# A change to a kernel

A Trainium2 kernel in raw Bass. Each change is traced through the code before it is run; then its result is given, and at the end why.

## The inputs

The reference program's inputs, by name, type and shape:

~~~text
L0_attn_x: float32 [2, 1024, 128]
L0_attn_Wq: float32 [128, 128]
L0_attn_Wk: float32 [128, 128]
L0_attn_Wv: float32 [128, 128]
L0_attn_Wo: float32 [128, 128]
L0_attn_lambda_q1: float32 [4]
L0_attn_lambda_k1: float32 [4]
L0_attn_lambda_q2: float32 [4]
L0_attn_lambda_k2: float32 [4]
L0_attn_subln_g: float32 [8]
L0_ffn_ln_w: float32 [128]
L0_ffn_Wg: float32 [128, 8]
L0_ffn_bg: float32 [8]
L0_ffn_W1a: float32 [8, 128, 512]
L0_ffn_b1a: float32 [8, 512]
L0_ffn_W1b: float32 [8, 128, 512]
L0_ffn_b1b: float32 [8, 512]
L0_ffn_W2: float32 [8, 512, 128]
L0_ffn_b2: float32 [8, 128]
L1_attn_attention_mask: int32 [4, 256]
L1_attn_ln_attn_g: float32 [128]
L1_attn_ln_attn_b: float32 [128]
L1_attn_Wq: float32 [128, 128]
L1_attn_bq: float32 [128]
L1_attn_Wk: float32 [128, 128]
L1_attn_bk: float32 [128]
L1_attn_Wv: float32 [128, 128]
L1_attn_bv: float32 [128]
L1_attn_ln_conv_g: float32 [128]
L1_attn_ln_conv_b: float32 [128]
L1_attn_conv_w: float32 [128, 32, 4]
L1_attn_conv_b: float32 [128]
L1_attn_ln_boom_g: float32 [128]
L1_attn_ln_boom_b: float32 [128]
L1_attn_Wb: float32 [512, 128]
L1_attn_bb: float32 [512]
L1_attn_Wu: float32 [128, 512]
L1_attn_bu: float32 [128]
L1_ffn_router_w: float32 [128, 16]
L1_ffn_router_b: float32 [16]
L1_ffn_w_gate: float32 [16, 128, 176]
L1_ffn_w_up: float32 [16, 128, 176]
L1_ffn_w_down: float32 [16, 176, 128]
L1_ffn_sw_gate: float32 [128, 176]
L1_ffn_sw_up: float32 [128, 176]
L1_ffn_sw_down: float32 [176, 128]
~~~

## The kernel

This version passes the check below. Parts that the changes do not touch are left out, as marked.

~~~python
import math
from contextlib import ExitStack
import concourse.bass as bass
from concourse import mybir
F32 = mybir.dt.float32
BF16 = mybir.dt.bfloat16
I32 = mybir.dt.int32
U32 = mybir.dt.uint32
ALU = mybir.AluOpType
ACT = mybir.ActivationFunctionType
AX = mybir.AxisListType.X
P = 128
NB, S = 2, 1024
N = NB * S
NT = N // P
QT = S // P
C = 512
NC = N // C
TPC = C // P
NH, HD = 16, 4
VD = 2 * HD + 1
NG = NB * 8
GB = 3
# ... lines 24 to 28 left out
FAR = 1 << 20
EPS_FFN = 1.1920928955078125e-07
OUT_POS = 5
CREDIT = 3
STEPS = 16
MAX_PER_STEP = (3, 2, 2, 2, 3, 2, 2, 2, 3, 2, 2, 2, 3, 2, 0, 0)
# ... lines 35 to 45 stand in the diff
R_N = R_SUBLN + 1
IN_V = 16 * (4 + 1 + 2 + 1 + 10)
def build(nc, a, out):
    with ExitStack() as ctx:
        program(nc, ctx, a, out)
def program(nc, ctx, a, out):
    def sb(name, shape, dt=F32):
        return ctx.enter_context(nc.sbuf_tensor(name, shape, dt))
    def sem(name):
        return ctx.enter_context(nc.semaphore(name))
    ident = sb("ident", [P, P])
    identb = sb("identb", [P, P], BF16)
    eps5 = sb("eps5", [P, 1])
# ... lines 59 to 64 stand in the diff
    mv = sb("mv", [P, NT, 2])
    std = sb("std", [P, NT])
    rstd = sb("rstd", [P, NT])
# ... lines 68 to 84 left out
    rw = sb("rw", [P, E1])
    rbb = sb("rbb", [P, E1])
    rev1 = sb("rev1", [P, E1])
# ... lines 88 to 96 stand in the diff
        wq2 = sa("wq2", [P, 4, P])
        cosT = sa("cosT", [P, S])
        sinT = sa("sinT", [P, S])
        ra = sa("ra", [P, 2, C])
        rb = sa("rb", [P, 2, C])
        parts = sa("parts", [P, 2, 3, N], BF16)
        ones_rows = sa("ones_rows", [NG * 4, 2, S], BF16)
        KM = [sa(f"KM{u}", [P, 4, S], BF16) for u in range(GB)]
        QG = [sa(f"QG{u}", [P, S], BF16) for u in range(GB)]
        Q2 = [sa(f"Q2{u}", [P, S], BF16) for u in range(GB)]
        VG = [sa(f"VG{u}", [P, QT, 2, VD]) for u in range(GB)]
        V = sa("V", [P, QT, NB * NH, VD])
        E = [sa(f"E{u}", [P, 4, C]) for u in range(3)]
        mx = [sa(f"mx{u}", [P, QT, 4]) for u in range(GB)]
        TM = sa("TM", [P, QT, 4, RH], BF16)
        PVs = sa("PVs", [P, S])
# ... lines 113 to 116 left out
    La = sb("La", [P, NT, E1])
    Lb = sb("Lb", [P, NT, E1])
    oh = sb("oh", [P, 2, NT, E1])
    top = sb("top", [P, 8, NT])
    WE = sb("WE", [P, NT, E0])
    WET = sb("WET", [E0, N])
# ... lines 123 to 127 left out
    gs = sb("gs", [P, 2, C])
    G = sb("G", [P, 2, 4, C])
    HT = sb("HT", [P, NB, S + 3])
    QF = sb("QF", [P, N])
    KF = sb("KF", [P, N])
    VF = sb("VF", [P, N])
# ... lines 134 to 139 left out
    invp = sb("invp", [P, S])
    onesS = sb("onesS", [P, S])
    onesb = sb("onesb", [P, P], BF16)
    selb = sb("selb", [P, E1, NT], BF16)
# ... lines 144 to 163 stand in the diff
    BK = [SM[0][:, 0:C], SM[0][:, C:2 * C], SM[1][:, 0:C], SM[1][:, C:2 * C],
# ... lines 165 to 172 stand in the diff
    dve_step = sem("dve_step")
    act_step = sem("act_step")
# ... lines 175 to 202 left out
    cwm_ready = sem("cwm_ready")
    up_ready, gelu_done = sem("up_ready"), sem("gelu_done")
# ... lines 205 to 217 stand in the diff
            self.eng, self.s, self.n = eng, s, 0
        def __call__(self, ins):
# ... lines 220 to 222 left out
    def use(g, pos):
        return 33 + 34 * g + pos
    @block.sync
    def _(sp):
        for t in range(0, NT, 4):
            sp.dma_start(X[:, t:t + 4, :],
                         a["x"].rearrange("b (t p) d -> p (b t) d", p=P)[:, t:t + 4, :]).then_inc(in_x, 16)
        sp.dma_start(ident[:], a["ident"]).then_inc(in_x, 16)
        for j, n in enumerate(("Wq", "Wk", "Wv", "Wo")):
# ... lines 232 to 234 left out
        for j, n in enumerate(("lq1", "lk1", "lq2", "lk2")):
            sp.dma_start(lamv[:, j, :], a[n].partition_broadcast(P)).then_inc(in_v, 16)
        sp.dma_start(VR[R_SUBLN:R_SUBLN + 1, :].rearrange("o (h d) -> o h d", h=NH),
                     a["subln_g"].partition_broadcast(NH).unsqueeze(0)).then_inc(in_v, 16)
# ... lines 239 to 241 left out
        for r, n in ((R_BQKV, "bq"), (R_BQKV + 1, "bk"), (R_BQKV + 2, "bv"), (R_GB, "ln_conv_g"),
                     (R_GB + 1, "ln_conv_b"), (R_GB + 2, "ln_attn_g"), (R_GB + 3, "ln_attn_b"),
                     (R_GB + 4, "ln_boom_g"), (R_GB + 5, "ln_boom_b"), (R_LNW, "ln_w")):
            sp.dma_start(VR[r:r + 1, :], a[n].unsqueeze(0)).then_inc(in_v, 16)
# ... lines 246 to 263 left out
        def load_group(u, g):
            sp.dma_start(QG[u][:], qrows[bass.ds(g, 1)].rearrange("g a r t -> (g a r) t")).then_inc(kq_loaded[u], 16)
            for aa in range(4):
                sp.dma_start(KM[u][RH * aa:RH * (aa + 1), aa, :],
                             krows[bass.ds(g, 1), aa].rearrange("g r t -> (g r) t")).then_inc(kq_loaded[u], 16)
# ... lines 269 to 280 left out
        for j, n in enumerate(("mWq", "mWk", "mWv")):
            sp.dma_start(w3[:, j, :], a[n]).then_inc(in_mix, 16)
        sp.dma_start(wb[:], a["Wb"].rearrange("(f p) d -> p f d", p=P)).then_inc(in_mix, 16)
        sp.dma_start(wu[:], a["Wu"].rearrange("d (f p) -> d f p", p=P)).then_inc(in_mix, 16)
# ... lines 285 to 300 stand in the diff
                load_group(u, i * GB + (GB + u))
        sp.wait_ge(pv_step, (NG - GB) * STEPS + CREDIT)
# ... lines 303 to 305 left out
        def load_expert0(u, e):
            sp.dma_start(w1a[:, u, :], a["W1a"][bass.ds(e, 1)].rearrange("e d f -> (e d) f")).then_inc(w0_loaded[u], 16)
            sp.dma_start(w1b[:, u, :], a["W1b"][bass.ds(e, 1)].rearrange("e d f -> (e d) f")).then_inc(w0_loaded[u], 16)
            sp.dma_start(w2[:, u, :, :],
                         a["W2"][bass.ds(e, 1)].rearrange("e (f p) d -> p (e f) d", p=P)).then_inc(w0_loaded[u], 16)
        for u in range(2):
            load_expert0(u, u)
        with sp.Fori(0, E0 // 2 - 1) as i:
# ... lines 314 to 344 stand in the diff
            sp.dma_start(ov[:, t:t + 4, :], XS[:, t:t + 4, :]).then_inc(stored, 16)
        sp.wait_ge(stored, 16 * NT // 4)
    @block.gpsimd
    def _(pool):
# ... lines 349 to 357 left out
        with pool.Fori(0, (NG - 1 - GB) // GB) as i:
            for u in range(GB):
                pool.wait_ge(pv_step, (i * GB + u) * STEPS + (STEPS + CREDIT))
                pool.tensor_copy(VG[u][:], V[:, :, bass.ds(2 * (i * GB + (GB + u)), 2), :]).then_inc(vg_ready, 1)
# ... lines 362 to 364 left out
        with pool.Fori(0, E0 // 2) as i:
            for u in range(2):
                pool.wait_ge(acc_done, i * 8 + (4 * u + 1))
# ... lines 368 to 388 stand in the diff
        pe.wait_ge(in_x, 16 * 5)
        for c in range(NC):
            for k in range(TPC):
                ins = pe.transpose(BK[c][:, P * k:P * (k + 1)], X[:, TPC * c + k, :], ident[:])
            ins.then_inc(xT_ready, 1)
        pe.wait_ge(in_v, IN_V)
        pe.transpose(BK[7][:, 0:R_N], VR[:], ident[0:R_N, 0:R_N]).then_inc(vec_ready, 1)
# ... lines 396 to 398 left out
        pe.sem_inc(pv_step, CREDIT)
        for j in range(2 * NC):
# ... lines 401 to 403 left out
            for y in range(2):
                ins = pe.matmul(BK[2 * (j % 4) + y], wq2[:, 2 * w + y, :], XT[:, C * c:C * (c + 1)],
# ... lines 406 to 414 left out
        def max_scores(v, k, pos, g):
            qt, aa = divmod(k, 4)
            slot = (1 + pos) % 2
            pe.wait_ge(s_taken, use(g, pos) + 1)
# ... lines 419 to 422 left out
        def max_rows(g, pos):
            slot = (1 + pos) % 2
            pe.wait_ge(tm_ready, g + 2)
            pe.wait_ge(s_taken, use(g, pos) + 1)
# ... lines 427 to 430 left out
        def turn_outputs(g, pos, phase):
            slot = (1 + pos) % 2
            pe.wait_ge(pv_evac, 2 * g + 1)
            pe.wait_ge(s_taken, use(phase, pos) + 1)
# ... lines 435 to 437 left out
        def group(g, u, round_, last):
            v = (u + 1) % GB
            pos = 0
# ... lines 441 to 443 left out
            def scores(s, aa):
# ... lines 445 to 448 left out
                pe.matmul(ST[(u + s + aa) % 3][:], KM[u][:, aa, P * kt:P * (kt + 1)],
                          Q2[u][:, C * half:C * (half + 1)], start=True, stop=True).then_inc(st_ready, 1)
# ... lines 451 to 461 left out
            for s in range(STEPS):
# ... lines 463 to 468 left out
                if todo:
                    max_scores(v, k, pos, g)
                    k, pos, todo = k + 1, pos + 1, todo - 1
# ... lines 472 to 474 left out
                while todo:
                    max_scores(v, k, pos, g)
                    k, pos, todo = k + 1, pos + 1, todo - 1
# ... lines 478 to 522 left out
        pe.sem_inc(y_ready, 2)
# ... lines 524 to 559 left out
        for c in range(NC):
            for k in range(TPC):
                t = TPC * c + k
                for tap in range(4):
                    lo = P * (t % QT) + tap
# ... lines 565 to 568 left out
        for j in range(3 * NC):
# ... lines 570 to 575 left out
            pe.matmul(BK[4 + j % 4], w3t[:, w, :], XT[:, C * c:C * (c + 1)], start=True, stop=True).then_inc(qkv_ready, 1)
        for c in range(NC):
            pe.wait_ge(pool_done, c // 2 + 1)
            for k in range(TPC):
                t = TPC * c + k
                ins = pe.transpose(BK[c][:, P * k:P * (k + 1)], QF[:, P * t:P * (t + 1)], ident[:])
            ins.then_inc(mo_ready, 1)
        turn(4, lambda t: XS[:, t, :], 4)
        for c in range(NC):
            pe.wait_ge(fm_ready, 5 * NC)
            for f in range(4):
                j = 4 * c + f
                pe.wait_ge(gelu_done, max(j - 3, 0))
                pe.matmul(BK[j % 4], wbt[:, f, :], XT[:, C * c:C * (c + 1)], start=True, stop=True).then_inc(up_ready, 1)
            pe.wait_ge(gelu_done, 4 * c + 4)
            for k in range(TPC):
                for f in range(4):
                    ins = pe.matmul(BK[4 + c][:, P * k:P * (k + 1)], G[:, c % 2, f, P * k:P * (k + 1)], wut[:, f, :],
# ... lines 594 to 658 stand in the diff
        for c in range(NC):
            act.wait_ge(xT_ready, c + 1)
            act.copy(XT[:, C * c:C * (c + 1)], BK[c]).then_inc(xT_copied, 1)
        act.wait_ge(vec_ready, 1)
        act.copy(VC[:], BK[7][:, 0:R_N]).then_inc(vec_copied, 1)
# ... lines 664 to 666 left out
        for c in range(NC):
            act.wait_ge(v_ready, c + 1)
# ... lines 669 to 678 stand in the diff
        def group(g, u, last):
            for s in range(STEPS):
# ... lines 681 to 690 left out
        with act.Fori(0, (NG - 1) // GB) as i:
# ... lines 692 to 695 left out
        def turned(r, dst, scale=None, shift=None, bank0=0):
            for c in range(NC):
                act.wait_ge(tr_ready, NC * r + c + 1)
                if scale is None:
# ... lines 700 to 716 left out
        act.activation(rden[:, 0:NT * NH], rden[:, NT * NH:2 * NT * NH], ACT.Sqrt, bias=eps5[:],
                       scale=1.0 / (2 * HD)).then_inc(std_ready, 1)
# ... lines 719 to 724 left out
        act.activation(top[:, 5, :], top[:, 4, :], ACT.Exp).then_inc(r0_exp, 1)
        for c in range(NC):
            act.wait_ge(wet_ready, c + 1)
            act.copy(WET[:, C * c:C * (c + 1)], BK[c][0:E0, :]).then_inc(wet_taken, 1)
# ... lines 729 to 738 left out
        for bank, dst, n in ((4, cwt, 4), (5, w3t, 3), (6, wbt, 4), (7, wut, 4)):
            act.copy(dst[:].rearrange("p j d -> p (j d)"), BK[bank][:, 0:P * n]).then_inc(tw_taken, 1)
# ... lines 741 to 743 left out
        turned(2, lambda c: HT[:, c // 2, 3 + C * (c % 2):3 + C * (c % 2 + 1)], VC[:, R_GB + 0:R_GB + 1], VC[:, R_GB + 1:R_GB + 2])
        deviation(mv[:, :, 1], eps5[:])
        turned(3, xt, VC[:, R_GB + 2:R_GB + 3], VC[:, R_GB + 3:R_GB + 4])
        for j in range(3 * NC):
            c, w = divmod(j, 3)
            act.wait_ge(qkv_ready, j + 1)
            act.activation((QF, KF, VF)[w][:, C * c:C * (c + 1)], BK[4 + j % 4], ACT.Identity,
# ... lines 751 to 753 left out
        for c in range(NC):
            if c >= 2:
                act.wait_ge(mo_ready, 4 * NC + c - 1)
            for f in range(4):
                j = 4 * c + f
                act.wait_ge(up_ready, j + 1)
# ... lines 760 to 792 stand in the diff
        dve.wait_ge(in_w, 16 * 4)
        dve.wait_ge(in_x, 16 * 5)
        dve.tensor_copy(identb[:], ident[:])
        for w in range(2):
# ... lines 797 to 799 left out
            scale = HD ** -0.5 if w == 0 else 1.0
            dve.tensor_scalar(dst, src, scale, None, ALU.mult)
            s5 = src.rearrange("p g a (h t) -> p g a h t", t=2)
            d5 = swp.rearrange("p g a (h t) -> p g a h t", t=2)
            for t in range(2):
                for aa in range(4):
                    ins = dve.tensor_scalar(d5[:, :, aa, :, t], s5[:, :, aa, :, 1 - t], scale, None, ALU.mult)
# ... lines 807 to 809 left out
        for j in range(2):
            dve.tensor_tensor(lamp[:, j, :], lamv[:, 2 * j, :], lamv[:, 2 * j + 1, :], ALU.mult)
        chain(dve.tensor_scalar(gfac[:], VC[:, R_SUBLN:R_SUBLN + 1], 1.0 - LAMBDA_INIT, None, ALU.mult))
        dve.reduce_sum(lams[:, 0:2], lamp[:], AX).then_inc(lam_sum, 1)
# ... lines 814 to 834 left out
        dve.sem_inc(s_taken, 2)
        def take_max(v, k, pos, g):
            qt, aa = divmod(k, 4)
            dve.wait_ge(s_ready, use(g, pos) + 1)
            dve.reduce_max(mx[v][:, qt, aa:aa + 1], SM[(1 + pos) % 2][:], AX).then_inc(s_taken, 1)
        def take_rows(g, v, pos):
            dve.wait_ge(s_taken, use(g, pos) + 2)
            dve.tensor_scalar(TM[:, :, :, 0], mx[v][:], -1.0, None, ALU.mult).then_inc(m_hi, 1)
            dve.wait_ge(m_hi, g + 2)
            dve.scalar_tensor_tensor(TM[:, :, :, 1], mx[v][:], -1.0, TM[:, :, :, 0],
                                     ALU.mult, ALU.subtract).then_inc(tm_ready, 1)
            dve.wait_ge(s_ready, use(g, pos) + 1)
            dve.tensor_tensor(Q2[v][:], SM[(1 + pos) % 2][:], QG[v][:], ALU.add).then_inc(s_taken, 1)
        def take_outputs(g, pos, phase):
            dve.wait_ge(s_ready, use(phase, pos) + 1)
# ... lines 850 to 852 left out
        def group(g, u):
            v, k, pos = (u + 1) % GB, 0, 0
            for s in range(STEPS):
# ... lines 856 to 858 left out
                for _ in range(MAX_PER_STEP[s]):
                    take_max(v, k, pos, g)
                    k, pos = k + 1, pos + 1
# ... lines 862 to 890 left out
        dve.reduce_sum(rden[:, NT * NH:2 * NT * NH], sq, AX).then_inc(var_ready, 1)
# ... lines 892 to 895 left out
        dve.sem_inc(tok_ready, NC)
        calls = [1]
        def norm_stats(src, rms=None):
# ... lines 899 to 906 left out
            else:
                chain(ins)
                chain(dve.tensor_tensor(rms, mv[:, :, 0], mv[:, :, 0], ALU.mult))
                dve.tensor_tensor(rms, rms, mv[:, :, 1], ALU.add).then_inc(var_ready, 1)
# ... lines 911 to 927 left out
        def row(v_, n=NT):
            return v_.unsqueeze(1).to_broadcast([P, n, v_.shape[-1]])
# ... lines 930 to 953 left out
        dve.tensor_tensor(top[:, 4, :], top[:, 2, :], top[:, 0, :], ALU.subtract).then_inc(top_diff, 1)
# ... lines 955 to 960 left out
        dve.tensor_tensor(WE[:], La[:, :, 0:E0], Lb[:, :, 0:E0], ALU.add).then_inc(we_ready, 1)
        add_out(X, X, 1)
        dve.sem_inc(g_done, 2)
        dve.sem_inc(acc_done, 5)
        with dve.Fori(0, E0 // 2) as i:
            def gate0(u, c, f):
# ... lines 967 to 970 left out
                dve.scalar_tensor_tensor(G[:, c % 2, f, :], BK[2 * (j % 2) + 1], VC[:, bass.ds(8 * i + (R_B1B + 4 * u + f), 1)],
                                         gs[:, j % 2, :], ALU.add, ALU.mult).then_inc(g_done, 1)
# ... lines 973 to 1000 left out
        normalise(X, X)
        norm_stats(X)
        normalise(XS, X, tok_ready)
        chain(dve.tensor_tensor(X0[:], X[:], row(rows[:, 0, :]), ALU.add))
        add_out(X0, X0, 2)
        norm_stats(X0)
        normalise(XS, X0, tok_ready)
        for b in range(NB):
            r = slice(S * b, S * (b + 1))
            dve.wait_ge(qkv_taken, 6 * (b + 1))
            chain(dve.tensor_tensor_scan(TMP[:, r], onesS[:], QF[:, r], 0.0, ALU.mult, ALU.add))
            chain(dve.tensor_tensor(TMP[:, r], TMP[:, r], invp[:], ALU.mult))
            chain(dve.tensor_tensor(TMP[:, r], TMP[:, r], KF[:, r], ALU.mult))
            chain(dve.tensor_tensor_scan(QF[:, r], onesS[:], TMP[:, r], 0.0, ALU.mult, ALU.add))
            chain(dve.tensor_tensor(QF[:, r], QF[:, r], invp[:], ALU.mult))
            dve.tensor_tensor(QF[:, r], QF[:, r], VF[:, r], ALU.mult).then_inc(pool_done, 1)
        add_out(X0, X0, 3, 0)
        norm_stats(X0)
        normalise(XS, X0, tok_ready)
        chain(dve.tensor_tensor(X[:], X[:], X0[:], ALU.add))
        chain(dve.tensor_tensor(X[:], X[:], row(rows[:, 1, :]), ALU.add))
# ... lines 1022 to 1028 stand in the diff
        dve.tensor_tensor(La[:], La[:], each(top[:, 0, :], E1), ALU.subtract).then_inc(prob_sub, 1)
        dve.wait_ge(prob_exp, 1)
        chain(dve.reduce_sum(top[:, 1, :], Lb[:], AX))
        chain(dve.reciprocal(top[:, 2, :], top[:, 1, :]))
        chain(dve.tensor_tensor(La[:], Lb[:], each(top[:, 2, :], E1), ALU.mult))
        top2(La[:], rev1[:], prod[:], Lb[:], E1)
        chain(dve.tensor_tensor(self_[:].rearrange("p e t -> p t e"), oh[:, 0], oh[:, 1], ALU.add))
        chain(dve.tensor_tensor_scan(cumf[:].rearrange("p e t -> p (e t)"), seg[:],
                                     self_[:].rearrange("p e t -> p (e t)"), 0.0, ALU.mult, ALU.add))
        dve.tensor_copy(selb[:], self_[:])
        dve.tensor_copy(ltrib[:], ltri[:])
        dve.tensor_tensor(cumb[:], cumf[:], self_[:], ALU.subtract).then_inc(sel_ready, 1)
# ... lines 1041 to 1100 stand in the diff
    "x": "L0_attn_x", "Wq": "L0_attn_Wq", "Wk": "L0_attn_Wk", "Wv": "L0_attn_Wv", "Wo": "L0_attn_Wo",
    "lq1": "L0_attn_lambda_q1", "lk1": "L0_attn_lambda_k1", "lq2": "L0_attn_lambda_q2", "lk2": "L0_attn_lambda_k2",
    "subln_g": "L0_attn_subln_g", "ln_w": "L0_ffn_ln_w", "Wg": "L0_ffn_Wg", "bg": "L0_ffn_bg",
# ... lines 1104 to 1109 left out
    "router_w": "L1_ffn_router_w", "router_b": "L1_ffn_router_b", "w_gate": "L1_ffn_w_gate",
    "w_up": "L1_ffn_w_up", "w_down": "L1_ffn_w_down", "sw_gate": "L1_ffn_sw_gate", "sw_up": "L1_ffn_sw_up",
    "sw_down": "L1_ffn_sw_down",
}
def _constants(np):
    f = np.float32
    d = np.arange(P) % HD
    freq = f(1.0) / f(0.0001) ** (f(2.0) * np.arange(HD // 2, dtype=f) / f(HD))
    angle = np.arange(S, dtype=f)[None, :] * freq[d // 2][:, None]
    sign = np.where(d % 2 == 0, f(-1.0), f(1.0))[:, None]
    return {
        "ident": np.eye(P, dtype=f),
        "cos": np.cos(angle.astype(np.float64)).astype(f),
# ... lines 1123 to 1129 stand in the diff
    }
def kernel(**inputs):
# ... lines 1132 to 1138 left out
    for name, v in {**given, **_constants(_np)}.items():
        arrays[f"in_{name}"] = v
        aps[name] = nc.dram_tensor(f"in_{name}", v.shape, _mybir.dt.from_np(v.dtype), kind="ExternalInput").ap()
    out = nc.dram_tensor("out", (NB, S, P), F32, kind="ExternalOutput").ap()
# ... lines 1143 to 1145 left out
~~~

## The check

Each version is built for the chip and then run in the instruction-level simulator with its race detector on. The run must end, and the outputs must be finite and agree with the reference within bounds. A version can fail by a data race, a semaphore race, a deadlock, NaN or inf, wrong values, a read of memory that it has not written, or a refusal by the build. The simulator fills memory that was never written with NaN and refuses most reads of bytes that still belong to an earlier tile.

## Change 1, to the kernel above

~~~diff
--- before.py
+++ after.py
@@ -35,11 +35,16 @@
 OUT_STEP = 2
 E0, F0 = 8, 512
 E1, F1 = 16, 176
-F1B = F1 - P
+FT = F1 // 2
 CAP = 320
-SLOTS = E1 * CAP
-CAPT = (CAP + P - 1) // P
-CAPR = CAP - (CAPT - 1) * P
+CR = 3
+CP = -(-CAP // CR)
+CAPN = CP * CR
+CAPS = CR * P
+SLOTS = E1 * CAPS
+RW = P + 2
+EB = 4
+ZEROED = 2 * N // S + 1
 R_B1A, R_B1B, R_BB, R_BQKV = 0, 4 * E0, 8 * E0, 8 * E0 + 4
 R_GB = R_BQKV + 3
 R_LNW, R_SUBLN = R_GB + 6, R_GB + 7
@@ -59,6 +64,7 @@
     epsf = sb("epsf", [P, 1])
     X = sb("X", [P, NT, P])
     XS = sb("XS", [P, NT, P])
+    empty = XS[:].rearrange("p t d -> p (t d)")[:, 0:CR * RW]
     XT = sb("XT", [P, N])
     TMP = sb("TMP", [P, N])
     stats = sb("stats", [P, NT, 6])
@@ -88,9 +94,10 @@
     base1 = sb("base1", [P, E1])
     seg = sb("seg", [P, E1 * NT])
     ltri = sb("ltri", [P, P])
+    rowid = sb("rowid", [P, NT, 2])
     ltrib = sb("ltrib", [P, P], BF16)
     swg = sb("swg", [P, 2, F1])
-    swd = sb("swd", [P, 2, P])
+    swd = sb("swd", [FT, 2, P])
     with ExitStack() as first:
         def sa(name, shape, dt=F32):
             return first.enter_context(nc.sbuf_tensor(name, shape, dt))
@@ -144,20 +151,20 @@
     cumb = sb("cumb", [P, E1, NT], BF16)
     self_ = sb("self_", [P, E1, NT])
     cumf = sb("cumf", [P, E1, NT])
-    posx = sb("posx", [P, 3, NT, E1])
+    posx = sb("posx", [P, 2, NT, E1])
     prod = sb("prod", [P, NT, E1])
-    idx = sb("idx", [P, 2, NT, 2], I32)
-    fidx = sb("fidx", [P, 6, NT])
-    wts = sb("wts", [P, 2, NT])
-    wg1 = sb("wg1", [P, 2, 2, F1])
-    wd1 = sb("wd1", [P, 2, 2, P])
-    XE = sb("XE", [P, 2, CAPT, P])
-    XET = sb("XET", [P, 2, CAP])
-    HS = sb("HS", [P, 2, C])
-    H = sb("H", [P, 2, 2, C])
-    YE = sb("YE", [P, 2, CAPT, P])
-    YG = sb("YG", [P, NT, 2, P])
-    zero_rows = sb("zero_rows", [P, SLOTS // P // 5 * P])
+    idx = sb("idx", [P, NT, 2], I32)
+    fidx = sb("fidx", [P, 2, NT])
+    XI = sb("XI", [P, NT, 2, RW])
+    wg1 = sb("wg1", [P, EB, 2, F1])
+    wd1 = sb("wd1", [FT, EB, 2, P])
+    XE = VF[:, 0:EB * CR * RW].rearrange("p (b r w) -> p b r w", b=EB, r=CR)
+    XET = sb("XET", [P, EB, CR, CP])
+    oid = sb("oid", [P, EB, CR], I32)
+    HS = sb("HS", [FT, 2, C])
+    H = sb("H", [FT, 2, 2, C])
+    YE = KF[:, 0:EB * CR * P].rearrange("p (b r d) -> p b r d", b=EB, r=CR)
+    YG = G[:].rearrange("p u f c -> p (u f c)").rearrange("p (t k d) -> p t k d", k=2, d=P)
     SM = [ctx.enter_context(nc.psum_tensor(f"SM{i}", [P, 2 * C], F32)) for i in range(2)]
     ST = [ctx.enter_context(nc.psum_tensor(f"ST{i}", [P, C], F32)) for i in range(3)]
     PV = ctx.enter_context(nc.psum_tensor("PVp", [P, C], F32))
@@ -165,8 +172,8 @@
           ST[0][:, :], ST[1][:, :], ST[2][:, :], PV[:, :]]
     qrows = nc.dram_tensor("qrows", [NG, 4, RH, S], BF16, kind="Internal").ap()
     krows = nc.dram_tensor("krows", [NG, 4, RH, S], BF16, kind="Internal").ap()
-    xslots = nc.dram_tensor("xslots", [SLOTS, P], F32, kind="Internal").ap()
-    yslots = nc.dram_tensor("yslots", [SLOTS, P], F32, kind="Internal").ap()
+    xslots = nc.dram_tensor("xslots", [SLOTS, RW], F32, kind="Internal").ap()
+    orows = nc.dram_tensor("orows", [2 * N, P], F32, kind="Internal").ap()
     in_x, in_w, in_tab, in_v, in_ffn, in_mix, in_moe = (sem(n) for n in (
         "in_x", "in_w", "in_tab", "in_v", "in_ffn", "in_mix", "in_moe"))
     const_set = sem("const_set")
@@ -205,13 +212,16 @@
     lg_ready, prob_exp, prob_sub = sem("lg_ready"), sem("prob_exp"), sem("prob_sub")
     sel_ready, pos_ready = sem("sel_ready"), sem("pos_ready")
     idx_ready, scattered, zeroed = sem("idx_ready"), sem("scattered"), sem("zeroed")
-    w1_loaded = [sem(f"w1_loaded{u}") for u in range(2)]
+    w1_loaded = [sem(f"w1_loaded{u}") for u in range(EB)]
+    y_scattered = [sem(f"y_scattered{u}") for u in range(EB)]
+    xi_ready, rows_weighed = sem("xi_ready"), sem("rows_weighed")
+    yg_loaded = [sem(f"yg_loaded{c}") for c in range(NC)]
     xe_ready, xe_taken = sem("xe_ready"), sem("xe_taken")
     qkv_ready, qkv_taken, pool_done = sem("qkv_ready"), sem("qkv_taken"), sem("pool_done")
     gu_ready, h_silu, h_done = sem("gu_ready"), sem("h_silu"), sem("h_done")
     ye_ready, ye_taken = sem("ye_ready"), sem("ye_taken")
-    y_stored = [sem(f"y_stored{u}") for u in range(2)]
-    gathered, result_ready, stored = sem("gathered"), sem("result_ready"), sem("stored")
+    shared_ready, shared_taken = sem("shared_ready"), sem("shared_taken")
+    result_ready, stored = sem("result_ready"), sem("stored")
     block = ctx.enter_context(nc.Block())
     class Chain:
         def __init__(self, eng, s):
@@ -285,16 +295,18 @@
         sp.dma_start(rows[:, 0, :], a["conv_b"].partition_broadcast(P)).then_inc(in_mix, 16)
         sp.dma_start(rows[:, 1, :], a["bu"].partition_broadcast(P)).then_inc(in_mix, 16)
         sp.dma_start(rw[:], a["router_w"]).then_inc(in_moe, 16)
+        sp.dma_start(rowid[:], a["rowid"]).then_inc(in_moe, 16)
         for dst, n in ((rbb[:], "router_b"), (rev1[:], "rev1"), (base1[:], "base1"), (seg[:], "seg")):
             sp.dma_start(dst, a[n].partition_broadcast(P)).then_inc(in_moe, 16)
         sp.dma_start(ltri[:], a["ltri"]).then_inc(in_moe, 16)
         sp.dma_start(swg[:, 0, :], a["sw_gate"]).then_inc(in_moe, 16)
         sp.dma_start(swg[:, 1, :], a["sw_up"]).then_inc(in_moe, 16)
-        sp.dma_start(swd[:, 0, :], a["sw_down"][0:P]).then_inc(in_moe, 16)
-        sp.dma_start(swd[0:F1B, 1, :], a["sw_down"][P:F1]).then_inc(in_moe, 16)
-        for j in range(SLOTS // S):
-            sp.dma_start(xslots[S * j:S * (j + 1)].rearrange("(p r) d -> p (r d)", p=P),
-                         PVs[:]).then_inc(zeroed, 16)
+        sp.dma_start(swd[:], a["sw_down"].rearrange("(f p) d -> p f d", p=FT)).then_inc(in_moe, 16)
+        flat = orows.rearrange("r d -> (r d)").rearrange("(p c) -> p c", p=P)
+        for lo in range(0, 2 * N, S):
+            sp.dma_start(flat[:, lo:lo + S], PVs[:]).then_inc(zeroed, 16)
+        sp.dma_start(xslots.rearrange("(e p r) d -> p e (r d)", e=E1, p=P),
+                     empty.unsqueeze(1).to_broadcast([P, E1, CR * RW])).then_inc(zeroed, 16)
         with sp.Fori(0, (NG - 1 - GB) // GB) as i:
             for u in range(GB):
                 sp.wait_ge(pv_step, (i * GB + u) * STEPS + (STEPS + CREDIT))
@@ -314,31 +326,31 @@
             for u in range(2):
                 sp.wait_ge(y_ready, 8 * i + (4 * u + 6))
                 load_expert0(u, 2 * i + (u + 2))
+        def load_weights1(b, e):
+            sp.dma_start(wg1[:, b, 0, :], a["w_gate"][bass.ds(e, 1)].rearrange("e d f -> (e d) f")).then_inc(w1_loaded[b], 16)
+            sp.dma_start(wg1[:, b, 1, :], a["w_up"][bass.ds(e, 1)].rearrange("e d f -> (e d) f")).then_inc(w1_loaded[b], 16)
+            sp.dma_start(wd1[:, b, :, :],
+                         a["w_down"][bass.ds(e, 1)].rearrange("e (f p) d -> p (e f) d", p=FT)).then_inc(w1_loaded[b], 16)
+        def load_slots1(b, e):
+            xr = xslots.rearrange("(e p r) d -> e p (r d)", e=E1, p=P)[bass.ds(e, 1), 0:CP]
+            sp.dma_start(XE[0:CP, b, :, :].rearrange("p r d -> p (r d)"),
+                         xr.rearrange("e p c -> (e p) c")).then_inc(w1_loaded[b], 16)
+        for b in range(EB):
+            load_weights1(b, b)
         sp.wait_ge(scattered, 16 * 2 * NT)
-        def load_expert1(u, e):
-            sp.dma_start(wg1[:, u, 0, :], a["w_gate"][bass.ds(e, 1)].rearrange("e d f -> (e d) f")).then_inc(w1_loaded[u], 16)
-            sp.dma_start(wg1[:, u, 1, :], a["w_up"][bass.ds(e, 1)].rearrange("e d f -> (e d) f")).then_inc(w1_loaded[u], 16)
-            wd = a["w_down"][bass.ds(e, 1)].rearrange("e f d -> (e f) d")
-            sp.dma_start(wd1[:, u, 0, :], wd[0:P, :]).then_inc(w1_loaded[u], 16)
-            sp.dma_start(wd1[0:F1B, u, 1, :], wd[P:F1, :]).then_inc(w1_loaded[u], 16)
-            xr = xslots.rearrange("(e c) d -> e c d", e=E1)[bass.ds(e, 1)].rearrange("e c d -> (e c) d")
-            sp.dma_start(XE[:, u, 0:2, :], xr[0:2 * P, :].rearrange("(c p) d -> p c d", p=P)).then_inc(w1_loaded[u], 16)
-            sp.dma_start(XE[0:CAPR, u, 2, :], xr[2 * P:CAP, :]).then_inc(w1_loaded[u], 16)
-        def store_expert1(u, e):
-            yr = yslots.rearrange("(e c) d -> e c d", e=E1)[bass.ds(e, 1)].rearrange("e c d -> (e c) d")
-            sp.dma_start(yr[0:2 * P, :].rearrange("(c p) d -> p c d", p=P), YE[:, u, 0:2, :]).then_inc(y_stored[u], 16)
-            sp.dma_start(yr[2 * P:CAP, :], YE[0:CAPR, u, 2, :]).then_inc(y_stored[u], 16)
-        for u in range(2):
-            load_expert1(u, u)
-        with sp.Fori(0, E1 // 2 - 1) as i:
-            for u in range(2):
-                sp.wait_ge(ye_ready, 2 * i + (NC + u + 1))
-                load_expert1(u, 2 * i + (u + 2))
-                sp.wait_ge(ye_taken, 2 * i + (NC + u + 3))
-                store_expert1(u, 2 * i + u)
-        for u in range(2):
-            sp.wait_ge(ye_taken, NC + E1 + 1 + u)
-            store_expert1(u, E1 - 2 + u)
+        for b in range(EB):
+            load_slots1(b, b)
+        with sp.Fori(0, E1 // EB - 1) as i:
+            for b in range(EB):
+                sp.wait_ge(y_scattered[b], i * (16 * CR) + 16 * CR)
+                load_weights1(b, i * EB + (EB + b))
+                load_slots1(b, i * EB + (EB + b))
+        for b in range(EB):
+            sp.wait_ge(y_scattered[b], 16 * CR * (E1 // EB))
+        for c in range(NC):
+            sp.dma_start(YG[:, TPC * c:TPC * (c + 1), :, :].rearrange("p t k d -> p t (k d)"),
+                         orows.rearrange("(t p k) d -> p t (k d)", p=P, k=2)[:, TPC * c:TPC * (c + 1), :])\
+                .then_inc(yg_loaded[c], 16)
         ov = out.rearrange("b (t p) d -> p (b t) d", p=P)
         for t in range(0, NT, 4):
             sp.wait_ge(result_ready, t // 4 + 1)
@@ -368,21 +380,22 @@
                 pool.tensor_copy(B1c[:, u, :], VC[:, bass.ds(8 * i + (R_B1A + 4 * u), 4)])
                 pool.tensor_copy(WEc[:, u, :].unsqueeze(2),
                                  WE[:, :, bass.ds(2 * i + u, 1)]).then_inc(wec_ready, 1)
-        pool.wait_ge(zeroed, 16 * (SLOTS // S))
+        pool.wait_ge(zeroed, 16 * ZEROED)
+        pool.wait_ge(xi_ready, 1)
         pool.wait_ge(idx_ready, 1)
         for t in range(NT):
             for k in range(2):
                 pool.indirect_dma_start(
-                    xslots[:, :], bass.IndirectOffsetOnAxis(ap=idx[:, 0, t, k:k + 1].bitcast(U32), axis=0),
-                    X[:, t, :], None, bounds_check=SLOTS - 1, oob_is_err=False).then_inc(scattered, 16)
-        for u in range(2):
-            pool.wait_ge(y_stored[u], 16 * E1 + 16)
-        for t in range(NT):
-            for k in range(2):
-                pool.indirect_dma_start(
-                    YG[:, t, k, :], None, yslots[:, :],
-                    bass.IndirectOffsetOnAxis(ap=idx[:, 1, t, k:k + 1].bitcast(U32), axis=0),
-                    bounds_check=SLOTS - 1, oob_is_err=False).then_inc(gathered, 16)
+                    xslots[:, :], bass.IndirectOffsetOnAxis(ap=idx[:, t, k:k + 1].bitcast(U32), axis=0),
+                    XI[:, t, k, :], None, bounds_check=SLOTS - 1, oob_is_err=False).then_inc(scattered, 16)
+        with pool.Fori(0, E1 // EB) as i:
+            for b in range(EB):
+                pool.wait_ge(ye_taken, i * EB + (b + 3))
+                pool.sem_inc(rows_weighed, 1)
+                for r in range(CR):
+                    pool.indirect_dma_start(
+                        orows[:, :], bass.IndirectOffsetOnAxis(ap=oid[0:CP, b, r:r + 1].bitcast(U32), axis=0),
+                        YE[0:CP, b, r, :], None, bounds_check=2 * N - 1, oob_is_err=False).then_inc(y_scattered[b], 16)
     @block.tensor
     def _(pe):
         pe.wait_ge(const_set, 2)
@@ -594,65 +607,73 @@
                                     start=(f == 0), stop=(f == 3))
             ins.then_inc(mo_ready, 1)
         turn(5, lambda t: X[:, t, :])
-        pe.wait_ge(in_moe, 16 * 9)
+        pe.wait_ge(in_moe, 16 * 10)
         pe.wait_ge(fm_ready, 6 * NC)
         for t in range(NT):
             ins = pe.matmul(BK[6][:, E1 * t:E1 * (t + 1)], XT[:, P * t:P * (t + 1)], rw[:], start=True, stop=True)
         ins.then_inc(lg_ready, 1)
         def up1(j, x, n, w):
             pe.wait_ge(h_done, j + 1)
-            f = j_f(j)
-            M = P if f == 0 else F1B
             for y in range(2):
-                ins = pe.matmul(BK[2 * f + y][0:M, 0:n], w[:, y, P * f:P * f + M], x, start=True, stop=True)
+                ins = pe.matmul(BK[2 * (j_parity(j)) + y][0:FT, 0:n], w(y), x, start=True, stop=True)
             ins.then_inc(gu_ready, 1)
-        def down1(n, rows_, w, hb):
-            pe.wait_ge(h_done, 2 * n + 4)
-            pe.wait_ge(ye_taken, n + 1)
-            for k, m in enumerate(rows_):
-                for f, K in ((0, P), (1, F1B)):
-                    ins = pe.matmul(BK[4 + hb][0:m, P * k:P * (k + 1)], H[0:K, hb, f, P * k:P * k + m],
-                                    w(f, K), start=(f == 0), stop=(f == 1))
+        def shared_down(c):
+            pe.wait_ge(h_done, 2 * c + 4)
+            pe.wait_ge(shared_taken, c + 1)
+            for k in range(TPC):
+                for f in range(2):
+                    ins = pe.matmul(BK[4 + c % 2][:, P * k:P * (k + 1)], H[:, c % 2, f, P * k:P * (k + 1)],
+                                    swd[:, f, :], start=(f == 0), stop=(f == 1))
+            ins.then_inc(shared_ready, 1)
+        def j_parity(j):
+            return j % 2
+        pe.wait_ge(sel_ready, 1)
+        pe.matmul(BK[7][:, 0:E1 * NT], ltrib[:], selb[:].rearrange("p e t -> p (e t)"), start=True, stop=False)
+        pe.matmul(BK[7][:, 0:E1 * NT], onesb[:], cumb[:].rearrange("p e t -> p (e t)"),
+                  start=False, stop=True).then_inc(pos_ready, 1)
+        for c in range(NC):
+            for f in range(2):
+                up1(2 * c + f, XT[:, C * c:C * (c + 1)], C, lambda y, f=f: swg[:, y, FT * f:FT * (f + 1)])
+            if c:
+                shared_down(c - 1)
+        shared_down(NC - 1)
+        def turn1(b, loads, e):
+            pe.wait_ge(w1_loaded[b], loads)
+            pe.wait_ge(xe_taken, e + 1)
+            for r in range(CR):
+                ins = pe.transpose(BK[6 + b % 2][:, CP * r:CP * (r + 1)], XE[0:CP, b, r, 0:P], ident[0:CP, 0:CP])
+            ins.then_inc(xe_ready, 1)
+        def gate_up1(b, e):
+            pe.wait_ge(xe_taken, e + 3)
+            for f in range(2):
+                pe.wait_ge(h_done, e * 2 + (2 * NC + f + 1))
+                for y in range(2):
+                    ins = pe.matmul(BK[2 * f + y][0:FT, 0:CAPN], wg1[:, b, y, FT * f:FT * (f + 1)],
+                                    XET[:, b, :, :].rearrange("p r c -> p (r c)"), start=True, stop=True)
+                ins.then_inc(gu_ready, 1)
+        def down1(b, e):
+            pe.wait_ge(h_done, e * 2 + (2 * NC + 4))
+            pe.wait_ge(ye_taken, e + 1)
+            for r in range(CR):
+                for f in range(2):
+                    ins = pe.matmul(BK[4 + b % 2][0:CP, P * r:P * (r + 1)], H[:, b % 2, f, CP * r:CP * (r + 1)],
+                                    wd1[:, b, f, :], start=(f == 0), stop=(f == 1))
             ins.then_inc(ye_ready, 1)
-        def j_f(j):
-            return j % 2
-        for c in range(NC):
-            for f in range(2):
-                up1(2 * c + f, XT[:, C * c:C * (c + 1)], C, swg)
-            if c:
-                down1(c - 1, [P] * TPC, lambda f, K: swd[0:K, f, :], (c - 1) % 2)
-            if c == 1:
-                pe.wait_ge(sel_ready, 1)
-                pe.matmul(BK[7][:, 0:E1 * NT], ltrib[:], selb[:].rearrange("p e t -> p (e t)"), start=True, stop=False)
-                pe.matmul(BK[7][:, 0:E1 * NT], onesb[:], cumb[:].rearrange("p e t -> p (e t)"),
-                          start=False, stop=True).then_inc(pos_ready, 1)
-        down1(NC - 1, [P] * TPC, lambda f, K: swd[0:K, f, :], (NC - 1) % 2)
-        pe.wait_ge(idx_ready, 1)
-        with pe.Fori(0, E1 // 2) as i:
-            for u in range(2):
-                pe.wait_ge(w1_loaded[u], 96 * i + 96)
-                for k in range(CAPT):
-                    m = P if k < CAPT - 1 else CAPR
-                    ins = pe.transpose(BK[6 + u][:, P * k:P * k + m], XE[0:m, u, k, :], ident[0:m, 0:m])
-                ins.then_inc(xe_ready, 1)
-            for u in range(2):
-                pe.wait_ge(xe_taken, 2 * i + (u + 1))
-                for f in range(2):
-                    M = P if f == 0 else F1B
-                    pe.wait_ge(h_done, i * 4 + (2 * NC + 2 * u + f + 1))
-                    for y in range(2):
-                        ins = pe.matmul(BK[2 * f + y][0:M, 0:CAP], wg1[:, u, y, P * f:P * f + M], XET[:, u, :],
-                                        start=True, stop=True)
-                    ins.then_inc(gu_ready, 1)
-            for u in range(2):
-                pe.wait_ge(h_done, i * 4 + (2 * NC + 2 * u + 4))
-                pe.wait_ge(ye_taken, i * 2 + (NC + u + 1))
-                for k in range(CAPT):
-                    m = P if k < CAPT - 1 else CAPR
-                    for f, K in ((0, P), (1, F1B)):
-                        ins = pe.matmul(BK[4 + u][0:m, P * k:P * (k + 1)], H[0:K, u, f, P * k:P * k + m],
-                                        wd1[0:K, u, f, :], start=(f == 0), stop=(f == 1))
-                ins.then_inc(ye_ready, 1)
+        turn1(0, 64, 0)
+        turn1(1, 64, 1)
+        gate_up1(0, 0)
+        with pe.Fori(0, E1 // EB - 1) as i:
+            for u in range(EB):
+                b, e = (u + 1) % EB, i * EB + (u + 1)
+                turn1((b + 1) % EB, 64 * i + (64 if u + 2 < EB else 128), e + 1)
+                gate_up1(b, e)
+                down1(u, e - 1)
+        for e in range(E1 - EB + 1, E1):
+            if e + 1 < E1:
+                turn1((e + 1) % EB, 16 * E1, e + 1)
+            gate_up1(e % EB, e)
+            down1((e - 1) % EB, e - 1)
+        down1(EB - 1, E1 - 1)
     @block.scalar
     def _(act):
         chain = Chain(act, act_step)
@@ -669,10 +690,8 @@
             b, kt = c // 2, TPC * (c % 2)
             act.copy(V[:, kt:kt + TPC, NH * b:NH * (b + 1), 0:2 * HD],
                      BK[2 * c].rearrange("p (k h d) -> p k h d", k=TPC, h=NH)).then_inc(v_copied, 1)
-        act.wait_ge(zeroed, 16 * (SLOTS // S))
+        act.wait_ge(zeroed, 16 * ZEROED)
         act.sem_inc(exp_done, CREDIT)
-        for u in range(2):
-            act.sem_inc(y_stored[u], 16)
         def evacuate(g, half):
             act.wait_ge(pv_step, g * STEPS + (QT * (half + 1) + CREDIT))
             act.copy(PVs[:, C * half:C * (half + 1)], PV[:]).then_inc(pv_evac, 1)
@@ -760,33 +779,43 @@
                 act.activation(G[:, c % 2, f, :], BK[j % 4], ACT.Gelu, bias=VC[:, R_BB + f:R_BB + f + 1]).then_inc(gelu_done, 1)
         deviation(mv[:, :, 1], eps5[:])
         turned(5, xt)
+        act.sem_inc(xe_taken, 2)
+        act.sem_inc(ye_taken, 2)
         act.wait_ge(prob_sub, 1)
         act.activation(Lb[:], La[:], ACT.Exp).then_inc(prob_exp, 1)
+        for k in range(2):
+            ins = act.copy(XI[:, :, k, 0:P], X[:])
+        ins.then_inc(xi_ready, 1)
         for j in range(2 * NC):
-            f = j % 2
-            M = P if f == 0 else F1B
             act.wait_ge(gu_ready, j + 1)
-            act.activation(HS[0:M, f, :], BK[2 * f][0:M, :], ACT.Silu).then_inc(h_silu, 1)
-        with act.Fori(0, E1 // 2) as i:
-            for u in range(2):
-                act.wait_ge(xe_ready, 2 * i + (u + 1))
-                act.copy(XET[:, u, :], BK[6 + u][:, 0:CAP]).then_inc(xe_taken, 1)
-            for u in range(2):
-                for f in range(2):
-                    M = P if f == 0 else F1B
-                    act.wait_ge(gu_ready, 4 * i + (2 * NC + 2 * u + f + 1))
-                    act.activation(HS[0:M, f, 0:CAP], BK[2 * f][0:M, 0:CAP], ACT.Silu).then_inc(h_silu, 1)
-            for u in range(2):
-                act.wait_ge(ye_ready, 2 * i + (NC + u + 1))
-                act.wait_ge(y_stored[u], 32 * i + 16)
-                act.copy(YE[:, u, 0:2, :], BK[4 + u][:, 0:2 * P].rearrange("p (k d) -> p k d", d=P))
-                act.copy(YE[0:CAPR, u, 2, :], BK[4 + u][0:CAPR, 2 * P:3 * P]).then_inc(ye_taken, 1)
+            act.activation(HS[:, j % 2, :], BK[2 * (j % 2)][0:FT, :], ACT.Silu).then_inc(h_silu, 1)
+        def silu1(e):
+            for f in range(2):
+                act.wait_ge(gu_ready, e * 2 + (2 * NC + f + 1))
+                act.activation(HS[:, f, 0:CAPN], BK[2 * f][0:FT, 0:CAPN], ACT.Silu).then_inc(h_silu, 1)
+        def weigh1(b, e):
+            act.wait_ge(ye_ready, e + 1)
+            for r in range(CR):
+                ins = act.activation(YE[0:CP, b, r, :], BK[4 + b % 2][0:CP, P * r:P * (r + 1)], ACT.Copy,
+                                     scale=XE[0:CP, b, r, P:P + 1])
+            ins.then_inc(ye_taken, 1)
+        silu1(0)
+        with act.Fori(0, E1 // EB - 1) as i:
+            for u in range(EB):
+                silu1(i * EB + (u + 1))
+                weigh1(u, i * EB + u)
+        for e in range(E1 - EB + 1, E1):
+            silu1(e)
+            weigh1((e - 1) % EB, e - 1)
+        weigh1(EB - 1, E1 - 1)
         deviation(mv[:, :, 1], eps5[:])
     @block.vector
     def _(dve):
         chain = Chain(dve, dve_step)
         dve.memset(KM[0][:], 0.0)
         dve.memset(PVs[:], 0.0)
+        chain(dve.memset(empty, 0.0))
+        dve.memset(empty.rearrange("p (r w) -> p r w", r=CR)[:, :, P + 1], float(FAR))
         dve.memset(PV[:], 0.0)
         dve.memset(eps5[:], EPS)
         dve.memset(epsf[:], EPS_FFN).then_inc(const_set, 1)
@@ -1022,7 +1051,7 @@
         add_out(X, X, 4)
         norm_stats(X)
         normalise(X, X, tok_ready)
-        dve.wait_ge(in_moe, 16 * 9)
+        dve.wait_ge(in_moe, 16 * 10)
         dve.wait_ge(lg_ready, 1)
         chain(dve.tensor_tensor(La[:], BK[6][:, 0:NT * E1].rearrange("p (t e) -> p t e", e=E1), row(rbb[:]), ALU.add))
         chain(dve.tensor_reduce(top[:, 0, :], La[:], AX, ALU.max))
@@ -1041,60 +1070,65 @@
         chain(dve.tensor_tensor(top[:, 4, :], top[:, 0, :], top[:, 2, :], ALU.add))
         chain(dve.tensor_scalar(top[:, 4, :], top[:, 4, :], 1e-9, None, ALU.add))
         chain(dve.reciprocal(top[:, 5, :], top[:, 4, :]))
-        dve.tensor_tensor(wts[:, 0, :], top[:, 0, :], top[:, 5, :], ALU.mult)
-        chain(dve.tensor_tensor(wts[:, 1, :], top[:, 2, :], top[:, 5, :], ALU.mult))
+        dve.tensor_tensor(XI[:, :, 0, P], top[:, 0, :], top[:, 5, :], ALU.mult)
+        dve.tensor_tensor(XI[:, :, 1, P], top[:, 2, :], top[:, 5, :], ALU.mult)
+        dve.tensor_copy(XI[:, :, :, P + 1], rowid[:])
         dve.sem_inc(h_done, 2)
-        def gate1(j, n, hb, f):
-            M = P if f == 0 else F1B
-            dve.wait_ge(h_silu, j)
-            dve.tensor_tensor(H[0:M, hb, f, 0:n], HS[0:M, f, 0:n], BK[2 * f + 1][0:M, 0:n], ALU.mult)\
-                .then_inc(h_done, 1)
-        def slots():
-            dve.wait_ge(pos_ready, 1)
-            pos = BK[7][:, 0:E1 * NT].rearrange("p (e t) -> p t e", e=E1)
-            dve.tensor_scalar(posx[:, 2], pos, float(CAP), None, ALU.is_lt)
-            dve.tensor_scalar(posx[:, 1], pos, float(CAP - 1), None, ALU.min)
-            chain(dve.tensor_tensor(posx[:, 0], pos, row(base1[:]), ALU.add))
-            dve.tensor_tensor(posx[:, 1], posx[:, 1], row(base1[:]), ALU.add)
-            chain(dve.scalar_tensor_tensor(posx[:, 0], posx[:, 2], -float(FAR), posx[:, 0], ALU.mult, ALU.add))
-            for k in range(2):
-                for m in range(3):
-                    chain(dve.tensor_tensor(prod[:], posx[:, m], oh[:, k], ALU.mult))
-                    chain(dve.reduce_sum(fidx[:, 3 * k + m, :], prod[:], AX))
-            for k in range(2):
-                dve.tensor_scalar(idx[:, 0, :, k], fidx[:, 3 * k, :], float(FAR), None, ALU.add)
-                dve.tensor_copy(idx[:, 1, :, k], fidx[:, 3 * k + 1, :])
-                ins = dve.tensor_tensor(wts[:, k, :], wts[:, k, :], fidx[:, 3 * k + 2, :], ALU.mult)
-            ins.then_inc(idx_ready, 1)
+        dve.wait_ge(pos_ready, 1)
+        pos = BK[7][:, 0:E1 * NT].rearrange("p (e t) -> p t e", e=E1)
+        dve.tensor_scalar(posx[:, 1], pos, float(CAP), None, ALU.is_ge)
+        chain(dve.tensor_tensor(posx[:, 0], pos, row(base1[:]), ALU.add))
+        chain(dve.scalar_tensor_tensor(posx[:, 0], posx[:, 1], float(FAR), posx[:, 0], ALU.mult, ALU.add))
+        for k in range(2):
+            chain(dve.tensor_tensor(prod[:], posx[:, 0], oh[:, k], ALU.mult))
+            chain(dve.reduce_sum(fidx[:, k, :], prod[:], AX))
+        dve.tensor_copy(idx[:].rearrange("p t k -> p k t"), fidx[:]).then_inc(idx_ready, 1)
+        def gate_shared(c, f):
+            j = 2 * c + f
+            dve.wait_ge(h_silu, j + 1)
+            if c >= 2 and f == 0:
+                dve.wait_ge(shared_ready, c - 1)
+            dve.tensor_tensor(H[:, c % 2, f, :], HS[:, f, :], BK[2 * f + 1][0:FT, :], ALU.mult).then_inc(h_done, 1)
         def shared_out(c):
-            dve.wait_ge(ye_ready, c + 1)
+            dve.wait_ge(shared_ready, c + 1)
             dve.tensor_tensor(XS[:, TPC * c:TPC * (c + 1), :], BK[4 + c % 2].rearrange("p (k d) -> p k d", d=P),
-                              XS[:, TPC * c:TPC * (c + 1), :], ALU.add).then_inc(ye_taken, 1)
-        dve.sem_inc(ye_taken, 2)
+                              XS[:, TPC * c:TPC * (c + 1), :], ALU.add).then_inc(shared_taken, 1)
+        dve.sem_inc(shared_taken, 2)
         chain(dve.tensor_scalar(XS[:], X[:], 2.0, None, ALU.mult))
         for c in range(NC):
             for f in range(2):
-                if c >= 2 and f == 0:
-                    dve.wait_ge(ye_ready, c - 1)
-                gate1(2 * c + f + 1, C, c % 2, f)
-            if c == 1:
-                slots()
+                gate_shared(c, f)
             if c:
                 shared_out(c - 1)
         shared_out(NC - 1)
-        with dve.Fori(0, E1 // 2) as i:
-            for u in range(2):
-                for f in range(2):
-                    if f == 0:
-                        dve.wait_ge(ye_ready, 2 * i + (NC + u - 1))
-                    gate1(4 * i + (2 * NC + 2 * u + f + 1), CAP, u, f)
-        dve.wait_ge(gathered, 16 * 2 * NT)
-        dve.wait_ge(idx_ready, 1)
-        for k in range(2):
-            for t in range(NT):
-                ins = dve.scalar_tensor_tensor(XS[:, t, :], YG[:, t, k, :], wts[:, k, t:t + 1], XS[:, t, :],
-                                               ALU.mult, ALU.add)
-            chain(ins)
+        def take_tokens1(b, e):
+            dve.wait_ge(xe_ready, e + 1)
+            dve.tensor_copy(oid[0:CP, b, :], XE[0:CP, b, :, P + 1])
+            dve.tensor_copy(XET[:, b, :, :].rearrange("p r c -> p (r c)"), BK[6 + b % 2][:, 0:CAPN]).then_inc(xe_taken, 1)
+        def gate1(b, e):
+            for f in range(2):
+                dve.wait_ge(h_silu, e * 2 + (2 * NC + f + 1))
+                if f == 0:
+                    dve.wait_ge(ye_taken, e + 1)
+                dve.tensor_tensor(H[:, b % 2, f, 0:CAPN], HS[:, f, 0:CAPN], BK[2 * f + 1][0:FT, 0:CAPN],
+                                  ALU.mult).then_inc(h_done, 1)
+        take_tokens1(0, 0)
+        take_tokens1(1, 1)
+        gate1(0, 0)
+        with dve.Fori(0, E1 // EB - 1) as i:
+            for u in range(EB):
+                b, e = (u + 1) % EB, i * EB + (u + 1)
+                take_tokens1((b + 1) % EB, e + 1)
+                gate1(b, e)
+        for e in range(E1 - EB + 1, E1):
+            if e + 1 < E1:
+                take_tokens1((e + 1) % EB, e + 1)
+            gate1(e % EB, e)
+        for c in range(NC):
+            dve.wait_ge(yg_loaded[c], 16)
+            t = slice(TPC * c, TPC * (c + 1))
+            for k in range(2):
+                chain(dve.tensor_tensor(XS[:, t, :], YG[:, t, k, :], XS[:, t, :], ALU.add))
         norm_stats(XS)
         normalise(XS, XS, result_ready)
 _NAMES = {
@@ -1123,7 +1157,9 @@
         "sin": np.sin(angle.astype(np.float64)).astype(f) * sign,
         "rev0": np.arange(E0, 0, -1).astype(f),
         "rev1": np.arange(E1, 0, -1).astype(f),
-        "base1": (np.arange(E1) * CAP).astype(f),
+        "base1": (np.arange(E1) * CAPS).astype(f),
+        "rowid": (2 * (np.arange(P)[:, None, None] + P * np.arange(NT)[None, :, None])
+                  + np.arange(2)[None, None, :]).astype(f),
         "seg": np.tile((np.arange(NT) > 0).astype(f), E1),
         "ltri": np.triu(np.ones((P, P), f), 1),
         "invp": f(1.0) / np.arange(1, S + 1, dtype=f),
~~~

### Trace

1. Inventory, in diff order.
 - Constants: FT=88, CR=3, CP=107, CAPN=321, CAPS=384, SLOTS=6144, RW=130, EB=4, ZEROED=5.
 - Buffers: `empty` is an XS view; `rowid`, XI and `oid` are new; XE lies on VF, YE on KF, YG on G; H, HS, `swd` and `wd1` get 88 partitions; `zero_rows` and `wts` go.
 - DRAM and semaphores: `xslots` is widened; `orows` replaces `yslots`; `y_scattered`, `xi_ready`, `rows_weighed`, `yg_loaded` and `shared_*` are new.
 - SP: zero stores, weight/slot loads, final loads. Pool: scatters both ways.
 - PE/ACT/DVE: position matmul moved first; shared expert gets its own semaphores; expert loop is skewed over four buffers.
 - Last hunks: DVE memsets, slot arithmetic, constants.

2. Shapes. `XE = VF[:, 0:EB * CR * RW]` takes 1560 of 2048 columns, YE takes 1536, YG 16·2·128=4096=2·4·512. `empty` is 390 columns. `flat` is [128,4096], written by four stores of 1024 plus one for `xslots`: 5 = ZEROED. `w_down` splits 176 = 2·88. Three transposes of 107 columns use 321 of a bank's 512; three 128-column outputs use 384. Merging `"e p c -> (e p) c"` over a sliced p looks doubtful, but e has size 1, and `krows[bass.ds(g, 1), aa]` merges a size-1 dim of unrelated stride in the same way.

3. Space in bytes per partition. Added: XI 16640, wg1 2816, wd1 2048, XET 2576, oid 48, rowid 128 = 24256. Removed: posx 1024, idx 128, fidx 256, wts 128, XE 3072, YE 3072, YG 16384, zero_rows 4096 = 28160. The late phase shrinks. The attention phase gains only rowid's 128; its total cannot be formed.

4. `in_moe`: rw, rowid, four broadcasts, ltri, two swg, one swd = 10, and both waits say `16 * 10`. The old printed list also counts 10 against a wait of 9, a slack that is now gone. Rowid is therefore present before DVE copies it.

5. Does anything zero-stored get overwritten or read unwritten? DVE does `chain(dve.memset(empty, 0.0))`, then the FAR column, then `const_set` on a later DVE instruction. SP's own wait is in left-out lines, and the old PVs stores already needed it. Overwriting of PVs is held by ACT's `act.wait_ge(zeroed, 16 * ZEROED)` before the `exp_done` credit. XS writers printed come after attention. Nothing printed breaks this.

6. Early weight loads: `load_weights1(b, b)` now precedes the `scattered` wait. Could wg1 overlap live attention scratch? SP has passed `y_ready` 8·2+10=26 by then, in the FFN expert phase, after attention's scratch is finished. The slot loads still follow `scattered` 512.

7. Indices. A slot is 384e+pos, pos ≤ 319. The load view `(e p r)` puts it at p=pos//3 ≤ 106, r=pos%3, all inside 0:107. Slot 320 stays empty: tokens 0, weight 0, id 1048576, skipped by `bounds_check=2 * N - 1`. Overflow gives base+pos+FAR > 6143, also skipped. Row ids are 2(p+128t)+k, matching `"(t p k) d -> p t (k d)"`. Dropped pairs read the zero rows of `orows`. All of these are exact in fp32.

8. XI. ACT writes columns 0:128 after `prob_sub`; DVE writes 128 and 129 before `idx_ready`. Pool waits on both `xi_ready` and `idx_ready`. Every byte is written, and the two writers touch disjoint columns.

9. Shared expert. `h_done` credit is 2. up1(j) waits j+1, meaning gate j−2 is done and banks 2f, 2f+1 and HS[f] are free. shared_down(c) waits `h_done` 2c+4, both gates, and `shared_taken` c+1, shared_out(c−2). H[c%2] is rewritten at c=2 after `shared_ready` 1. No cycle: shared_down(0) sits in PE's c=1 trip, before it.

10. Position matmul into BK[7]: PE waits `sel_ready`, later than add_out and logit reads. Does turn1(1) overwrite BK[7] before DVE reads pos? It waits `w1_loaded[1]` 64, whose slot load follows `scattered`, hence `idx_ready`, hence the pos reads. Closed.

11. First down1 has no `shared_taken` wait: may it hit BK[4] before shared_out(2) reads it? It waits `h_done` 0·2+12; the twelfth count is gate1(0,f=1), after shared_out(3) on VectorE. The Trainium skill's PSUM page states VectorE's queue is strict FIFO, so the earlier PSUM reads are over. H[0] and H[1] are rewritten only after `shared_ready` 3 and 4.

12. Expert semaphores. `xe_taken`: ACT gives 2. turn1(e) waits e+1, so take e−2; gate_up1(e) waits e+3, so take e. Can DVE's increment confuse turn1(1)'s wait for 2? DVE takes only after turn1(0), which already needed ACT's single +2. `ye_taken` is ACT only: down1 e+1 means weigh e−2, gate1 e+1 the same for H, and Pool i·4+b+3 means weigh e.

13. gate_up1(e,f) waits 2e+8+f+1: e=0 gives 9 and 10, the last shared gates; e=1 gives 11 and 12, gate1(0). silu1 waits 2e+8+f+1 on `gu_ready`, correct after eight shared counts.

14. PE loads, i=0: u=0 turns expert 2 at 64, u=1 expert 3 at 64, u=2 expert 4 at 128, u=3 expert 5 at 128. Does u=2 deadlock? It needs `y_scattered[0]` 48, hence weigh(0), hence down(0), issued at u=0. u=3 needs down(1), issued at u=1. Middle trip i=1,u=2 turns expert 8 at 192, needing down(4), issued at u=0. Tail experts 14 and 15 use 256 = 4·64.

15. Gate/weigh order: gate1(2) needs weigh(0); PE's down(0) precedes gate_up(2), and ACT's weigh(0) precedes silu(2). At e=15, gate needs weigh(13), issued at e=14. No ring.

16. Reuse of XE[b], YE[b], oid[b], XET[b]: SP reloads after all three scatters complete (48 per round). The next round's scatter cannot begin before that load, so no mixed increments satisfy the wait. oid is copied before the XET copy carrying `xe_taken`; Pool reaches it through gate_up1, down1 and weigh1. The final trip waits 192 per buffer, and Pool's last `ye_taken` wait is 3·4+6=18 = 2+16. `rows_weighed` is never waited on.

17. Same-engine read of XS after shared_out(3): no `chain` follows it. DVE later waits `h_silu` for expert 1, which follows PE's `h_done` 11, itself later than shared_out(3). The final adds are chained.

18. Operand rules: ACTIVATE reads PSUM with a per-partition SBUF scale, [107,1] at partition 0; Copy with this scale form has no printed precedent. DVE gate reads one PSUM input. Pool touches only SBUF and DRAM. KF, VF and G had their last readers before `sel_ready`.

19. Weighing: no fault was found. The riskiest new access is reloading XE[b] while its scale column may be in use, closed by `sp.wait_ge(y_scattered[b], i * (16 * CR) + 16 * CR)` behind Pool's `ye_taken` wait. Residual doubt is in left-out lines and the builder's view of the Copy scale. The forecast is a pass.

Verdict before the run: it passes the check (chance of passing: 80 in 100).

### Result

The version passed the check.

## Why change 1 passed

A near version failed with a semaphore race:

~~~text
SemaphoreRace: DVE (I-7161) waits for semaphore $185 yg_loaded >= 16, which can be met by SP (I-471) (incremented it to 16) and also by SP (I-474) (incremented it to 64): on hardware the wait may pass after either.
~~~

From that version to this one:

~~~diff
--- before.py
+++ after.py
@@ -215,5 +215,6 @@
     w1_loaded = [sem(f"w1_loaded{u}") for u in range(EB)]
     y_scattered = [sem(f"y_scattered{u}") for u in range(EB)]
-    xi_ready, rows_weighed, yg_loaded = sem("xi_ready"), sem("rows_weighed"), sem("yg_loaded")
+    xi_ready, rows_weighed = sem("xi_ready"), sem("rows_weighed")
+    yg_loaded = [sem(f"yg_loaded{c}") for c in range(NC)]
     xe_ready, xe_taken = sem("xe_ready"), sem("xe_taken")
     qkv_ready, qkv_taken, pool_done = sem("qkv_ready"), sem("qkv_taken"), sem("pool_done")
@@ -350,5 +351,5 @@
             sp.dma_start(YG[:, TPC * c:TPC * (c + 1), :, :].rearrange("p t k d -> p t (k d)"),
                          orows.rearrange("(t p k) d -> p t (k d)", p=P, k=2)[:, TPC * c:TPC * (c + 1), :])\
-                .then_inc(yg_loaded, 16)
+                .then_inc(yg_loaded[c], 16)
         ov = out.rearrange("b (t p) d -> p (b t) d", p=P)
         for t in range(0, NT, 4):
@@ -1125,5 +1126,5 @@
             gate1(e % EB, e)
         for c in range(NC):
-            dve.wait_ge(yg_loaded, 16 * (c + 1))
+            dve.wait_ge(yg_loaded[c], 16)
             t = slice(TPC * c, TPC * (c + 1))
             for k in range(2):
~~~

Four SP loads fill YG one after another, with no wait between them, and DVE starts adding chunk 0 while later chunks may still be in flight. The near version put all four on one `yg_loaded` and waited for `16 * (c + 1)`. Its message says DVE's wait for 16 can be met by I-471 (to 16) and also by I-474 (to 64). Those are likely the first and fourth chunk loads, since four loads of 16 make 64.

The deciding rule is in the message and in the Trainium skill's DMA page. One DMA's increment comes from up to 16 engines that finish independently, so with two DMAs in flight on one semaphore, early completions of a later load can fill an earlier load's count. DVE could then read a chunk of YG that has not landed.

This version has `yg_loaded = [sem(f"yg_loaded{c}") for c in range(NC)]`, one increment `.then_inc(yg_loaded[c], 16)` each, and `dve.wait_ge(yg_loaded[c], 16)`. Only one load can supply each 16.

The other shared counts wait for everything in flight: `16 * CR` per round on `y_scattered[b]`, and 64 per round on `w1_loaded[b]` (three weight loads and one slot load). The next round on a buffer starts only after its scatters are complete.

The trace in hindsight. The forecast was right. The recounts hold: 24256 and 28160 bytes, ten `in_moe` loads, `h_done` 9 to 12, 128 and 192 on `w1_loaded`, 18 on `ye_taken`.

The trace has a gap, however: `yg_loaded` appears only in step 1. No step tests the four unordered YG loads against DVE's waits, which is where the near version broke. Step 16 applied the right test to `y_scattered` only.

Step 5 rested on SP's left-out wait before the zero stores. Step 18 left open the Copy activation with a per-partition scale; the pass settles that the build and simulator accept it and that values agree. Step 2's doubt about the merged view is settled likewise. Behaviour on the chip is not run.

To carry over. When several DMAs are in flight together and a consumer waits for them one at a time, check that each has its own semaphore; a shared one is sound only if the wait takes the full count of everything in flight, or if every increment that it does not count is ordered after the wait or after the increments that it counts.
